# Pairwise field interaction: a matrix product per pair, times a second field

A Trainium2 kernel in Tile, and a series of changes to it. Each change is traced through the code, then its result is given.

The kernel walks 496 field pairs in half pairs of 512 batch columns: `first(u)` starts the products of a half on TensorE and `second` finishes it LAG steps later. The first 15 pairs use one float32 matmul per half; the others split weights and inputs into float32r parts, sum two products, scale them in PSUM on ScalarE and add a third product, which together give all four partial products. VectorE multiplies the PSUM result by the field `x_sb[j]`, and groups of four pairs (the first and the last group in parts) are stored from the ScalarE queue. Weight chunks of eight pairs pass through three slots of tag "w", which also hold field 0 once, and the `todo` list issues at most one `split_w` or `split_x` per pair on ScalarE and GpSimd, with the last subtract of `split_x` left to VectorE for the fields from 10 up. Slots and recorded dependencies order the engines, apart from a few kinds of instruction pairs declared independent.

## The reference

~~~python
import numpy as np
import jax
import jax.numpy as jnp
def _softmax(x, axis=-1):
    return jax.nn.softmax(x, axis=axis)
def _gelu(x):
    return jax.nn.gelu(x, approximate=True)
def _silu(x):
    return jax.nn.silu(x)
def _sigmoid(x):
    return jax.nn.sigmoid(x)
def _layernorm(x, axis=-1, eps=1e-5):
    m = jnp.mean(x, axis=axis, keepdims=True)
    v = jnp.var(x, axis=axis, keepdims=True)
    return (x - m) / jnp.sqrt(v + eps)
def _scatter_add(tgt, idx, src, axis=0):
    return tgt.at[idx].add(src)
def _segment_sum(src, seg, n):
    return jax.ops.segment_sum(src, seg, n)
kernel_name = 'mk_rec_standalone_d1_rec_d1349f'
def setup_inputs(seed: int = 0):
    np.random.seed(seed)
    _w = jnp.asarray
    def _rec_inputs():
        import jax
        import jax.numpy as jnp
        _rk = jax.random.key(seed)
        r_inputs = 7.22013e-05 + 1.00017 * jax.random.normal(jax.random.fold_in(_rk, 1), (1024, 32, 128), jnp.float32)
        return r_inputs
    r_inputs = _rec_inputs()
    def _L0_rec_setup():
        import jax, jax.numpy as jnp
        import numpy as np
        import itertools
        FIELD_SIZE = 32
        EMBED_SIZE = 128
        _pairs = np.array(list(itertools.combinations(range(FIELD_SIZE), 2)), dtype=np.int32)
        I_IDX = jnp.asarray(_pairs[:, 0])
        J_IDX = jnp.asarray(_pairs[:, 1])
        key = jax.random.key(seed)
        k1, k2 = jax.random.split(key)
        B = 2048
        P = FIELD_SIZE * (FIELD_SIZE - 1) // 2
        inputs = jax.random.normal(k1, (B, FIELD_SIZE, EMBED_SIZE), dtype=jnp.float32)
        W = jax.random.normal(k2, (P, EMBED_SIZE, EMBED_SIZE), dtype=jnp.float32) * (1.0 / np.sqrt(EMBED_SIZE))
        return {'inputs': inputs, 'W': W}
    _L0_rec_all = _L0_rec_setup()
    _L0_rec_in = {k: v for k, v in _L0_rec_all.items() if k in ('W', )}
    del _L0_rec_all
    return {
        "r_inputs": r_inputs,
        "L0_rec_W": _L0_rec_in["W"],
    }
def reference(r_inputs, L0_rec_W):
    import jax
    import jax.numpy as jnp
    def _L0_rec_ref(inputs, W):
        import jax, jax.numpy as jnp
        import numpy as np
        import itertools
        FIELD_SIZE = 32
        EMBED_SIZE = 128
        _pairs = np.array(list(itertools.combinations(range(FIELD_SIZE), 2)), dtype=np.int32)
        I_IDX = jnp.asarray(_pairs[:, 0])
        J_IDX = jnp.asarray(_pairs[:, 1])
        v_i = inputs[:, I_IDX, :]
        v_j = inputs[:, J_IDX, :]
        transformed = jnp.einsum('bpd,ped->bpe', v_i, W)
        return transformed * v_j
    y = _L0_rec_ref(r_inputs, L0_rec_W)
    return y
~~~

## The kernel

This version passes the check below.

~~~python
from contextlib import ExitStack
import concourse.bass as bass
import concourse.tile as tile
from concourse import mybir
from concourse._compat import with_exitstack
F32 = mybir.dt.float32
F32R = mybir.dt.float32r
ALU = mybir.AluOpType
P = 128
NF = 32
NQ = NF * (NF - 1) // 2
BT = 1024
HB = 512
WC = 2
WL = 8
OG = 4
EPS = 2.0**-12
NATIVE = 5
SHARED = 16
XDLAG = 10
LAG = 3
PB = 4
WB = 3
WLEAD = 12
XAFTER = 54
XLEAD = 5
XG = 4
NE = 14
ROWS = 8 * NE
WAPART = tuple(range(12, 62, 2))
BACK = 3
XAT = (313, 219, 141, 52)
OWAIT = 20
SLAG = 2
PB = 4
def _pairs():
    return [(i, j) for i in range(NF - 2, -1, -1) for j in range(i + 1, NF)]
@with_exitstack
def kernel_body(
    ctx: ExitStack,
    tc: tile.TileContext,
    xt: bass.AP,
    wt: bass.AP,
    out: bass.AP,
):
    nc = tc.nc
    pairs = _pairs()
    nchunk = NQ // WC
    xpool = ctx.enter_context(tc.tile_pool(name="x", bufs=1))
    spool = ctx.enter_context(tc.tile_pool(name="xs", bufs=2))
    rpool = ctx.enter_context(tc.tile_pool(name="wr", bufs=WB))
    wpool = ctx.enter_context(tc.tile_pool(name="ws", bufs=4))
    opool = ctx.enter_context(tc.tile_pool(name="o", bufs=1))
    ppool = ctx.enter_context(tc.tile_pool(name="ps", bufs=PB, space=bass.MemoryType.PSUM))
    x_sb = {}
    def load_x(f, pieces=1, eng=None):
        if f == 0:
            t = rpool.tile([P, WL, P], F32, tag="w", name="x_0").rearrange("p q e -> p (q e)")
        else:
            t = xpool.tile([P, BT], F32, tag=f"x{f}", name=f"x_{f}")
        s = BT // pieces
        for k in range(pieces):
            (eng or nc.sync).dma_start(out=t[:, k * s : (k + 1) * s], in_=xt[f, :, k * s : (k + 1) * s])
        x_sb[f] = t
    w_raw = {}
    mark = xpool.tile([32, 16], F32, tag="mark", name="mark")
    def move_on(k):
        nc.gpsimd.dma_start(out=mark[: 2 * k], in_=xt[0, : 2 * k, :16].rearrange("(b a) n -> a b n", a=k))
    def load_apart(dst, src):
        nc.gpsimd.dma_start(out=dst[:ROWS], in_=src[:ROWS].rearrange("(b a) m n -> a b m n", a=NE))
        nc.sync.dma_start(out=dst[ROWS:], in_=src[ROWS:])
    def load_group(k):
        t = xpool.tile([P, XG, BT], F32, tag=f"g{k}", name=f"x_g{k}")
        f = XG * k + 1
        nc.sync.dma_start(out=t, in_=xt[f : f + XG].rearrange("m d b -> (m d b)").rearrange("(d m b) -> d m b", m=XG, b=BT))
        for m in range(XG):
            x_sb[f + m] = t[:, m, :]
    def load_w(c, splits=(0, WL), eng=nc.sync):
        w_raw[c] = rpool.tile([P, WL, P], F32, tag="w", name=f"w_{c}")
        if c in WAPART:
            load_apart(w_raw[c], wt[c])
            return
        for a, b in zip(splits, splits[1:]):
            eng.dma_start(out=w_raw[c][:, a:b, :], in_=wt[c, :, a:b, :])
    scaled, taken, halved = {}, {}, {}
    def apart(inst, other, reason="the halves of a pair lie in two banks"):
        if other is not None:
            tc.declare_no_dep(inst.ins, other.ins, reason=reason)
    w_s, spent = {}, []
    def split_w(c, u):
        k = c * WC % WL
        raw = w_raw[c * WC // WL][:, k : k + WC, :].rearrange("p q e -> p (q e)")
        h, l, d = [wpool.tile([P, WC * P], F32R, tag=t, name=f"{t}_{c}") for t in ("wh", "wl", "wd")]
        halved[c] = nc.scalar.mul(h, raw, 1.0 - 2.0**-13)
        apart(halved[c], halved.get(c - 4), "one engine writes both, in order")
        nc.gpsimd.tensor_tensor(l, raw, h.bitcast(F32), ALU.subtract)
        nc.gpsimd.tensor_scalar(d, h.bitcast(F32), EPS, 1.0, ALU.mult, ALU.mult)
        nc.gpsimd.tensor_tensor(d, l.bitcast(F32), d.bitcast(F32), ALU.subtract)
        w_s[c] = (h, l, d)
        if (c + 1) * WC % WL == 0:
            spent.append(c * WC // WL)
    x_s = {}
    later = []
    def split_x(f, a, u):
        if a == 0:
            x_s[f] = [spool.tile([P, BT], F32R, tag=t, name=f"{t}_{f}") for t in ("xh", "xl", "xd")]
        s = slice(a, a + HB)
        h, l, d = [t[:, s] for t in x_s[f]]
        nc.scalar.mul(h, x_sb[f][:, s], 1.0 - 2.0**-13)
        nc.gpsimd.tensor_tensor(l, x_sb[f][:, s], h.bitcast(F32), ALU.subtract)
        nc.gpsimd.tensor_scalar(l, l.bitcast(F32), 1.0 / EPS, 1.0, ALU.mult, ALU.mult)
        if f > NF - 2 - NATIVE - SHARED:
            later.append((min(u + XDLAG, 2 * first_q[f] + LAG - 1), d, h.bitcast(F32), l.bitcast(F32)))
        else:
            nc.gpsimd.tensor_tensor(d, h.bitcast(F32), l.bitcast(F32), ALU.subtract)
    nq0 = NATIVE * (NATIVE + 1) // 2
    c0 = nq0 // WC
    first_q = {i: q for q, (i, j) in reversed(list(enumerate(pairs)))}
    todo = []
    for c in range(c0, nchunk):
        todo.append(((c - 3) * WC + 1, max(c * WC, nq0), lambda u, c=c: split_w(c, u)))
    for i in range(NF - 2 - NATIVE, -1, -1):
        for a in range(0, BT, HB):
            todo.append((first_q[i + 1] + 1 if i < NF - 3 - NATIVE else 2, first_q[i], lambda u, i=i, a=a: split_x(i, a, u)))
    todo.sort(key=lambda t: t[1])
    load_w(0, (0, 1, WL), nc.sync)
    load_x(NF - 2, pieces=2, eng=nc.scalar)
    load_x(NF - 1, pieces=2, eng=nc.scalar)
    load_x(NF - 3)
    load_x(NF - 4)
    load_w(1, eng=nc.sync)
    for f in range(NF - 5, NF - 4 - XLEAD, -1):
        load_x(f)
    load_w(2, eng=nc.sync)
    w_at = {}
    for c in range(WB, -(-NQ // WL)):
        free = (c - WB + 1) * WL if (c - WB) * WL < nq0 else 0
        early = 0 if XAFTER < c <= XAFTER + WB else WLEAD - 6
        if c not in WAPART:
            w_at[max(c * WL - 3 * WC - 5 - early, free)] = c
    x_at = XAFTER * WL - 11
    assert x_at not in w_at and len(w_at) == NQ // WL - WB - len(WAPART)
    back = []
    w_next = list(WAPART)
    ngroup = NF // XG // 2
    group_at = {q: k for k, q in enumerate(XAT)}
    assert all(q < first_q[XG * k + XG + 1] for q, k in group_at.items())
    until = {f"g{k}": q - OWAIT for q, k in group_at.items()}
    used = {t: n - 9 for n, t in enumerate(("s0", "s1", "s2", *sorted(until, reverse=True)))}
    def out_tile(g):
        t = min((t for t in used if (g + 1) * OG <= until.get(t, NQ + OG)), key=used.get)
        used[t] = g
        pool = xpool if t in until else opool
        return pool.tile([P, OG, BT], F32, tag=t, name=f"ot_{g}")
    ctx.enter_context(tc.manual_schedule())
    po, ots, stores = {}, {}, []
    def first(u):
        q, h = divmod(u, 2)
        i, c = pairs[q][0], q // WC
        r = slice(q % WC * P, (q % WC + 1) * P)
        s = slice(h * HB, (h + 1) * HB)
        if h == 0:
            po[q] = ppool.tile([P, BT], F32, tag="po", name=f"po_{q}")
        if q < nq0:
            nc.tensor.matmul(po[q][:, s], w_raw[q // WL][:, q % WL, :], x_sb[i][:, s], start=True, stop=True)
        else:
            for t in (0, 1):
                m = nc.tensor.matmul(po[q][:, s], w_s[c][t][:, r], x_s[i][t][:, s], start=t == 0, stop=t == 1)
                apart(m, scaled.get(u - 1) if h else None)
            scaled[u] = nc.scalar.mul(po[q][:, s], po[q][:, s], 1.0 + EPS)
            apart(scaled[u], taken.get(q - PB), "TensorE's products, which this waits for, have waited for it")
    def second(u):
        q, h = divmod(u, 2)
        i, j = pairs[q]
        r = slice(q % WC * P, (q % WC + 1) * P)
        s = slice(h * HB, (h + 1) * HB)
        if q >= nq0:
            m = nc.tensor.matmul(
                po[q][:, s], w_s[q // WC][2][:, r], x_s[i][2][:, s], start=False, stop=True, skip_group_check=True
            )
            apart(m, scaled[u ^ 1])
        g, k = divmod(q, OG)
        if k == 0 and h == 0:
            ots[g] = out_tile(g)
        if q >= NQ - 2:
            nc.vector.tensor_tensor(ots[g][:, k, s], po[q][:, s], x_sb[j][:, s], ALU.mult)
        elif h == 1:
            taken[q] = nc.vector.tensor_tensor(ots[g][:, k, :], po.pop(q), x_sb[j], ALU.mult)
        if q >= NQ - 2:
            stores.append((u + SLAG, out[g, :, k, s], ots[g][:, k, s]))
        elif g == 0 or q >= NQ - OG:
            if h == 1:
                stores.append((u + SLAG, out[g, :, k], ots[g][:, k]))
        elif k == OG - 1 and h == 1:
            stores.append((u + SLAG, out[g], ots[g]))
    for u in range(2 * NQ + LAG + SLAG):
        q = u // 2
        if u < 2 * NQ:
            i, j = pairs[q]
            if u % 2 == 0 and j == i + 1 and XG * ngroup < i - 2 - XLEAD:
                load_x(i - 2 - XLEAD)
            first(u)
            if u == 2 * nq0:
                move_on(5)
            if u % 2 == 0 and q in group_at:
                load_group(group_at[q])
            if u % 2 == 1 and q in w_at:
                load_w(w_at[q])
            if u % 2 == 0 and q in back:
                move_on(16 - NE if w_next else 13)
            if u == 2 * x_at + 1:
                load_x(0)
        if LAG <= u < 2 * NQ + LAG:
            second(u - LAG)
        while stores and stores[0][0] <= u - LAG:
            nc.scalar.dma_start(*stores.pop(0)[1:])
        if u % 2 == 1:
            ready = [t for t in todo if t[0] <= q]
            if ready:
                ready[0][2](u)
                todo.remove(ready[0])
        if w_next and (XAFTER if w_next[0] == XAFTER + 2 else w_next[0] - WB) in spent:
            load_w(w_next.pop(0))
            back.append(q + BACK)
        while later and later[0][0] <= u:
            nc.vector.tensor_tensor(*later.pop(0)[1:], ALU.subtract)
    assert not todo and not later and not stores
def kernel(**inputs):
    import numpy as _np
    import concourse.bacc as _bacc
    from concourse.bass_utils import run_bass_kernel_spmd as _run
    perm = _np.array([i * (2 * NF - 1 - i) // 2 + j - i - 1 for i, j in _pairs()])
    x = _np.asarray(inputs["r_inputs"])
    w = _np.asarray(inputs["L0_rec_W"])
    xt = _np.ascontiguousarray(x.transpose(1, 2, 0))
    for f in range(1, XG * 4, XG):
        xt[f : f + XG] = xt[f : f + XG].transpose(1, 0, 2).copy().reshape(XG, P, BT)
    wt = _np.ascontiguousarray(w[perm].reshape(NQ // WL, WL, P, P).transpose(0, 3, 1, 2))
    for c in WAPART:
        wt[c, :ROWS] = wt[c, :ROWS].reshape(NE, 8, WL, P).transpose(1, 0, 2, 3).reshape(ROWS, WL, P).copy()
    nc = _bacc.Bacc("TRN2", target_bir_lowering=False, num_devices=1, dynamic_dma_scratch_size=2048)
    arrays, args = {}, []
    for name, a in (("xt", xt), ("wt", wt)):
        arrays[f"in_{name}_dram"] = a
        args.append(nc.dram_tensor(f"in_{name}_dram", a.shape, mybir.dt.from_np(a.dtype), kind="ExternalInput").ap())
    args.append(nc.dram_tensor("out_0_dram", (-(-NQ // OG), P, OG, BT), F32, kind="ExternalOutput").ap())
    with tile.TileContext(nc) as tc:
        kernel_body(tc, *args)
    r = _run(nc, [arrays], core_ids=[0])
    got = r.results[0]["out_0_dram"]
    y = _np.empty((BT, NQ, P), _np.float32)
    y[:, perm, :] = got.transpose(3, 0, 2, 1).reshape(BT, -1, P)[:, :NQ]
    return y
~~~

## The check

Each version is built for the chip and then run in the instruction-level simulator with its race detector on. The run must end, and the outputs must be finite and agree with the reference within bounds. A version can fail by a data race (a PSUM bank conflict among them), a semaphore race, a deadlock, NaN or inf, wrong values, a read of memory that it has not written, or a refusal by the build. The simulator fills memory that was never written with NaN and refuses most reads of bytes that still belong to an earlier tile. Tile gives a tile its slot at its first write; tiles of one tag take their slots in the order in which the code first writes them, while other ready work may be reordered; a deadlock over slots is found when the kernel is built.

## Change 1, to the kernel above

~~~diff
--- before.py
+++ after.py
@@ -18,7 +18,7 @@
 NATIVE = 5
 SHARED = 16
 XDLAG = 10
-LAG = 3
+LAG = 2
 PB = 4
 WB = 3
 WLEAD = 12
@@ -27,7 +27,7 @@
 XG = 4
 NE = 14
 ROWS = 8 * NE
-WAPART = tuple(range(12, 62, 2))
+WAPART = (45, 47, 49, 51, 54, 58, 60)
 BACK = 3
 XAT = (313, 219, 141, 52)
 OWAIT = 20
@@ -86,7 +86,7 @@
     def apart(inst, other, reason="the halves of a pair lie in two banks"):
         if other is not None:
             tc.declare_no_dep(inst.ins, other.ins, reason=reason)
-    w_s, spent = {}, []
+    w_s = {}
     def split_w(c, u):
         k = c * WC % WL
         raw = w_raw[c * WC // WL][:, k : k + WC, :].rearrange("p q e -> p (q e)")
@@ -97,8 +97,6 @@
         nc.gpsimd.tensor_scalar(d, h.bitcast(F32), EPS, 1.0, ALU.mult, ALU.mult)
         nc.gpsimd.tensor_tensor(d, l.bitcast(F32), d.bitcast(F32), ALU.subtract)
         w_s[c] = (h, l, d)
-        if (c + 1) * WC % WL == 0:
-            spent.append(c * WC // WL)
     x_s = {}
     later = []
     def split_x(f, a, u):
@@ -136,12 +134,11 @@
     for c in range(WB, -(-NQ // WL)):
         free = (c - WB + 1) * WL if (c - WB) * WL < nq0 else 0
         early = 0 if XAFTER < c <= XAFTER + WB else WLEAD - 6
-        if c not in WAPART:
-            w_at[max(c * WL - 3 * WC - 5 - early, free)] = c
+        w_at[max(c * WL - 3 * WC - 5 - early, free)] = c
     x_at = XAFTER * WL - 11
-    assert x_at not in w_at and len(w_at) == NQ // WL - WB - len(WAPART)
+    assert x_at not in w_at and len(w_at) == NQ // WL - WB
+    w_q = {c: q for q, c in w_at.items()}
     back = []
-    w_next = list(WAPART)
     ngroup = NF // XG // 2
     group_at = {q: k for k, q in enumerate(XAT)}
     assert all(q < first_q[XG * k + XG + 1] for q, k in group_at.items())
@@ -206,8 +203,10 @@
                 load_group(group_at[q])
             if u % 2 == 1 and q in w_at:
                 load_w(w_at[q])
+                if w_at[q] in WAPART:
+                    back.append(q + BACK)
             if u % 2 == 0 and q in back:
-                move_on(16 - NE if w_next else 13)
+                move_on(16 - NE if q < w_q[WAPART[-1]] else 13)
             if u == 2 * x_at + 1:
                 load_x(0)
         if LAG <= u < 2 * NQ + LAG:
@@ -219,9 +218,6 @@
             if ready:
                 ready[0][2](u)
                 todo.remove(ready[0])
-        if w_next and (XAFTER if w_next[0] == XAFTER + 2 else w_next[0] - WB) in spent:
-            load_w(w_next.pop(0))
-            back.append(q + BACK)
         while later and later[0][0] <= u:
             nc.vector.tensor_tensor(*later.pop(0)[1:], ALU.subtract)
     assert not todo and not later and not stores
~~~

The change lowers LAG from 3 to 2, replaces WAPART with a shorter tuple, drops the spent and w_next mechanism, and issues every later load_w, with its move_on, from w_at. Two things are to be checked: whether each "w" slot's last readers are issued before the load that reuses it, x_0 included, and whether each "xd" half is written by the later queue before second multiplies with it.

`split_w(c)` is ready at q = 2c - 5 and due at 2c, or at 15 for c = 7. `todo` issues one item per q in due order, so each `split_w` goes out at its odd ready q and `split_x` halves from f = 23 on take even q. For k >= 2 the last readers of w_k, in `split_w(4k + 3)`, stand at q = 8k + 1; outside w_55 to w_57 `load_w(k + 3)` stands at 8k + 7. w_3 and w_4 load at 8 and 16, after the direct matmuls on w_0 and w_1 end at 7 and 14.

x_0 loads at 421, after w_52's readers at 417; w_55 at 429 and w_56 at 437 follow readers at 425 and 433. x_0 is read at 436 and 438, w_55 last at 441, before w_57 at 445 and w_58 at 447. Readers always come first.

For f >= 10 the subtract is due by step `2 * first_q[f] + LAG - 1`, here 2 * first_q[f] + 1, and due values never fall along `later`. `second` first multiplies at 2 * first_q[f] + 2. For f = 23 the halves are due at 55 and 57, the multiply at 58. Smaller f subtract inside `split_x`.

Verdict: it passes the check.

Result: the version passed the check.

## Change 2, to the kernel above

~~~diff
--- before.py
+++ after.py
@@ -51,7 +51,7 @@
     rpool = ctx.enter_context(tc.tile_pool(name="wr", bufs=WB))
     wpool = ctx.enter_context(tc.tile_pool(name="ws", bufs=4))
     opool = ctx.enter_context(tc.tile_pool(name="o", bufs=1))
-    ppool = ctx.enter_context(tc.tile_pool(name="ps", bufs=PB, space=bass.MemoryType.PSUM))
+    ppool = ctx.enter_context(tc.tile_pool(name="ps", bufs=8, space=bass.MemoryType.PSUM))
     x_sb = {}
     def load_x(f, pieces=1, eng=None):
         if f == 0:
~~~

The change sets the bufs of ppool to the literal 8 in place of PB, while each po tile stays [P, BT] and PB stays 4 elsewhere. Two things are to be checked: whether the slots that the "po" tag asks for fit in the PSUM banks, and whether apart(scaled[u], taken.get(q - PB)) drops only a dependency that other waits still enforce.

Each po tile is `[P, BT]` in F32, so it takes 1024 x 4 = 4096 bytes of every partition. The pool has the one tag "po", and a tag reserves `bufs` slots of its largest tile: 8 x 4096 = 32768 bytes per partition. The Trainium skill's page "PSUM — Partial Sum Buffer" gives a partition 8 banks of 2 KiB, which is 16384 bytes. A po tile covers two banks, one for each half of 512 columns, so eight slots ask for sixteen banks where eight exist. In the code's order at most three pairs are open at once with LAG = 3, but the reservation counts slots and not open pairs.

`apart(scaled[u], taken.get(q - PB))` names the multiply of pair q - 4, because PB is still 4. Eight slots used in turn would bring pair q to the slot of pair q - 8, so these two instructions would touch different banks and the call would drop no ordering that any byte needs. That place holds no fault. The pool itself cannot be placed in PSUM, and the build refuses it.

Verdict: the build refuses it.

Result: the version was refused by the build.

~~~text
ValueError: Not enough space for pool "ps" with 32 kb per partition, max_allocated=0 in MemoryType.PSUM. There was 8 banks left
  Pool allocated at kernel.py:54
  line 248, in kernel: kernel_body(tc, *args)
~~~

## Change 3, to the kernel above

~~~diff
--- before.py
+++ after.py
@@ -19,7 +19,6 @@
 SHARED = 16
 XDLAG = 10
 LAG = 3
-PB = 4
 WB = 3
 WLEAD = 12
 XAFTER = 54
@@ -32,7 +31,6 @@
 XAT = (313, 219, 141, 52)
 OWAIT = 20
 SLAG = 2
-PB = 4
 def _pairs():
     return [(i, j) for i in range(NF - 2, -1, -1) for j in range(i + 1, NF)]
 @with_exitstack
@@ -51,7 +49,7 @@
     rpool = ctx.enter_context(tc.tile_pool(name="wr", bufs=WB))
     wpool = ctx.enter_context(tc.tile_pool(name="ws", bufs=4))
     opool = ctx.enter_context(tc.tile_pool(name="o", bufs=1))
-    ppool = ctx.enter_context(tc.tile_pool(name="ps", bufs=PB, space=bass.MemoryType.PSUM))
+    ppool = ctx.enter_context(tc.tile_pool(name="ps", bufs=8, space=bass.MemoryType.PSUM))
     x_sb = {}
     def load_x(f, pieces=1, eng=None):
         if f == 0:
@@ -82,17 +80,12 @@
             return
         for a, b in zip(splits, splits[1:]):
             eng.dma_start(out=w_raw[c][:, a:b, :], in_=wt[c, :, a:b, :])
-    scaled, taken, halved = {}, {}, {}
-    def apart(inst, other, reason="the halves of a pair lie in two banks"):
-        if other is not None:
-            tc.declare_no_dep(inst.ins, other.ins, reason=reason)
     w_s, spent = {}, []
     def split_w(c, u):
         k = c * WC % WL
         raw = w_raw[c * WC // WL][:, k : k + WC, :].rearrange("p q e -> p (q e)")
         h, l, d = [wpool.tile([P, WC * P], F32R, tag=t, name=f"{t}_{c}") for t in ("wh", "wl", "wd")]
-        halved[c] = nc.scalar.mul(h, raw, 1.0 - 2.0**-13)
-        apart(halved[c], halved.get(c - 4), "one engine writes both, in order")
+        nc.scalar.mul(h, raw, 1.0 - 2.0**-13)
         nc.gpsimd.tensor_tensor(l, raw, h.bitcast(F32), ALU.subtract)
         nc.gpsimd.tensor_scalar(d, h.bitcast(F32), EPS, 1.0, ALU.mult, ALU.mult)
         nc.gpsimd.tensor_tensor(d, l.bitcast(F32), d.bitcast(F32), ALU.subtract)
@@ -159,33 +152,26 @@
         i, c = pairs[q][0], q // WC
         r = slice(q % WC * P, (q % WC + 1) * P)
         s = slice(h * HB, (h + 1) * HB)
-        if h == 0:
-            po[q] = ppool.tile([P, BT], F32, tag="po", name=f"po_{q}")
+        po[u] = ppool.tile([P, HB], F32, tag="po", name=f"po_{u}")
         if q < nq0:
-            nc.tensor.matmul(po[q][:, s], w_raw[q // WL][:, q % WL, :], x_sb[i][:, s], start=True, stop=True)
+            nc.tensor.matmul(po[u], w_raw[q // WL][:, q % WL, :], x_sb[i][:, s], start=True, stop=True)
         else:
             for t in (0, 1):
-                m = nc.tensor.matmul(po[q][:, s], w_s[c][t][:, r], x_s[i][t][:, s], start=t == 0, stop=t == 1)
-                apart(m, scaled.get(u - 1) if h else None)
-            scaled[u] = nc.scalar.mul(po[q][:, s], po[q][:, s], 1.0 + EPS)
-            apart(scaled[u], taken.get(q - PB), "TensorE's products, which this waits for, have waited for it")
+                nc.tensor.matmul(po[u], w_s[c][t][:, r], x_s[i][t][:, s], start=t == 0, stop=t == 1)
+            nc.scalar.mul(po[u], po[u], 1.0 + EPS)
     def second(u):
         q, h = divmod(u, 2)
         i, j = pairs[q]
         r = slice(q % WC * P, (q % WC + 1) * P)
         s = slice(h * HB, (h + 1) * HB)
         if q >= nq0:
-            m = nc.tensor.matmul(
-                po[q][:, s], w_s[q // WC][2][:, r], x_s[i][2][:, s], start=False, stop=True, skip_group_check=True
+            nc.tensor.matmul(
+                po[u], w_s[q // WC][2][:, r], x_s[i][2][:, s], start=False, stop=True, skip_group_check=True
             )
-            apart(m, scaled[u ^ 1])
         g, k = divmod(q, OG)
         if k == 0 and h == 0:
             ots[g] = out_tile(g)
-        if q >= NQ - 2:
-            nc.vector.tensor_tensor(ots[g][:, k, s], po[q][:, s], x_sb[j][:, s], ALU.mult)
-        elif h == 1:
-            taken[q] = nc.vector.tensor_tensor(ots[g][:, k, :], po.pop(q), x_sb[j], ALU.mult)
+        nc.vector.tensor_tensor(ots[g][:, k, s], po.pop(u), x_sb[j][:, s], ALU.mult)
         if q >= NQ - 2:
             stores.append((u + SLAG, out[g, :, k, s], ots[g][:, k, s]))
         elif g == 0 or q >= NQ - OG:
~~~

The change gives each half pair its own [P, HB] po tile out of eight, multiplies each half separately on VectorE, and removes PB, apart and every declared non-dependency. Two things are to be checked: whether eight "po" tiles fit PSUM and each slot's last reader precedes its reuse, and whether the start=False matmul in second adds to po[u] only after nc.scalar.mul has scaled it.

`ppool.tile([P, HB], F32, tag="po", ...)` is 512 x 4 = 2048 bytes per partition, one bank. Eight slots take 8 banks, exactly the PSUM of a partition. `first(u)` needs the slot of po_{u-8}, whose last reader is the VectorE multiply in `second(u - 8)`, issued at step u - 8 + LAG = u - 5. The scaling and third product of that half are also issued by then, so a wait for the slot points only at earlier work on every queue.

For a split pair two matmuls in `first(u)` write `po[u]`, with start on t = 0 only, and `nc.scalar.mul(po[u], po[u], 1.0 + EPS)` rewrites it. `second(u)` comes three steps later and writes the same tile with `start=False`; no declared non-dependency remains, so it waits for ScalarE.

By the Trainium skill's "PSUM — Partial Sum Buffer", ScalarE writes leave the has_written bits as they are, and a start matmul clears only its own bank. No other tile shares this bank before po_{u+8}. The bits are still set, so the third product is added to the scaled sum.

Verdict: it passes the check.

Result: the version passed the check.

## Change 4, on top of change 3

~~~diff
--- before.py
+++ after.py
@@ -80,7 +80,7 @@
             return
         for a, b in zip(splits, splits[1:]):
             eng.dma_start(out=w_raw[c][:, a:b, :], in_=wt[c, :, a:b, :])
-    w_s, spent = {}, []
+    w_s = {}
     def split_w(c, u):
         k = c * WC % WL
         raw = w_raw[c * WC // WL][:, k : k + WC, :].rearrange("p q e -> p (q e)")
@@ -90,8 +90,6 @@
         nc.gpsimd.tensor_scalar(d, h.bitcast(F32), EPS, 1.0, ALU.mult, ALU.mult)
         nc.gpsimd.tensor_tensor(d, l.bitcast(F32), d.bitcast(F32), ALU.subtract)
         w_s[c] = (h, l, d)
-        if (c + 1) * WC % WL == 0:
-            spent.append(c * WC // WL)
     x_s = {}
     later = []
     def split_x(f, a, u):
@@ -129,12 +127,11 @@
     for c in range(WB, -(-NQ // WL)):
         free = (c - WB + 1) * WL if (c - WB) * WL < nq0 else 0
         early = 0 if XAFTER < c <= XAFTER + WB else WLEAD - 6
-        if c not in WAPART:
-            w_at[max(c * WL - 3 * WC - 5 - early, free)] = c
+        w_at[max(c * WL - 3 * WC - 5 - early, free)] = c
     x_at = XAFTER * WL - 11
-    assert x_at not in w_at and len(w_at) == NQ // WL - WB - len(WAPART)
+    assert x_at not in w_at and len(w_at) == NQ // WL - WB
+    w_q = {c: q for q, c in w_at.items()}
     back = []
-    w_next = list(WAPART)
     ngroup = NF // XG // 2
     group_at = {q: k for k, q in enumerate(XAT)}
     assert all(q < first_q[XG * k + XG + 1] for q, k in group_at.items())
@@ -192,8 +189,10 @@
                 load_group(group_at[q])
             if u % 2 == 1 and q in w_at:
                 load_w(w_at[q])
+                if w_at[q] in WAPART:
+                    back.append(q + BACK)
             if u % 2 == 0 and q in back:
-                move_on(16 - NE if w_next else 13)
+                move_on(16 - NE if q < w_q[WAPART[-1]] else 13)
             if u == 2 * x_at + 1:
                 load_x(0)
         if LAG <= u < 2 * NQ + LAG:
@@ -205,9 +204,6 @@
             if ready:
                 ready[0][2](u)
                 todo.remove(ready[0])
-        if w_next and (XAFTER if w_next[0] == XAFTER + 2 else w_next[0] - WB) in spent:
-            load_w(w_next.pop(0))
-            back.append(q + BACK)
         while later and later[0][0] <= u:
             nc.vector.tensor_tensor(*later.pop(0)[1:], ALU.subtract)
     assert not todo and not later and not stores
~~~

The change drops spent and w_next, so that w_at places every later load_w, the WAPART ones included, and move_on is chosen by comparing q with w_q. Two things are to be checked: whether every gpsimd reader of a "w" slot's old tile is issued before the load_apart that reuses it, and whether the "w" slots around x_0 free up in the order the loads of w_54 to w_58 need.

`load_apart` puts rows up to ROWS = 112 on the gpsimd queue, which also carries the subtract in `split_w` that reads `raw`. `split_w(c)` is ready at q = 2c - 5 and due five later, or six for c = 7; `todo` issues one item per q in due order, with `split_w` ahead in a tie, so each goes out at its ready q. From w_2 on the last readers of w_k stand in `split_w(4k + 3)` at q = 8k + 1. For c in WAPART other than 56, `w_at` puts the load at 8c - 17, which for c = k + 3 is 8k + 7: w_12 loads at 79, after w_9's readers at 73. The gpsimd queue meets the readers before the load that waits for them.

Around x_0 the first writes come at q = 415 (w_54), 421 (x_0), 429, 437, 445 and 447 (w_55 to w_58). The first four follow the last readers of w_51, w_52, w_53 and w_54, at 409, 417, 425 and 433. `split_x(0, a, u)` reads x_0 at 436 and 438, and w_55 is last read at 441, so both slots are free of later readers before w_57 and w_58. No load waits on work behind it.

Verdict: it passes the check.

Result: the version passed the check.

## Change 5, on top of change 1

~~~diff
--- before.py
+++ after.py
@@ -32,7 +32,6 @@
 XAT = (313, 219, 141, 52)
 OWAIT = 20
 SLAG = 2
-PB = 4
 def _pairs():
     return [(i, j) for i in range(NF - 2, -1, -1) for j in range(i + 1, NF)]
 @with_exitstack
@@ -51,7 +50,7 @@
     rpool = ctx.enter_context(tc.tile_pool(name="wr", bufs=WB))
     wpool = ctx.enter_context(tc.tile_pool(name="ws", bufs=4))
     opool = ctx.enter_context(tc.tile_pool(name="o", bufs=1))
-    ppool = ctx.enter_context(tc.tile_pool(name="ps", bufs=PB, space=bass.MemoryType.PSUM))
+    ppool = ctx.enter_context(tc.tile_pool(name="ps", bufs=8, space=bass.MemoryType.PSUM))
     x_sb = {}
     def load_x(f, pieces=1, eng=None):
         if f == 0:
~~~

The change removes the second PB = 4 line and gives ppool a literal bufs=8, leaving the [P, BT] po tiles and the apart calls as they are. Two things are to be checked: whether the PB in taken.get(q - PB) is still defined and the dependency dropped there is enforced by other waits, and whether the "po" slots requested fit in the PSUM banks.

`PB = 4` also stands directly after `LAG = 2`, and the diff deletes only the line after `SLAG = 2`. The name is therefore still bound to 4, and `taken.get(q - PB)` looks up the multiply of pair q - 4. With eight slots used in turn, pair q would come to the slot of pair q - 8, so `scaled[u]` and `taken[q - 4]` would touch different banks. The call would drop nothing that protects a byte, and this place holds.

A po tile is still `[P, BT]` in F32, 1024 x 4 = 4096 bytes of each partition, with both halves in one tile. "po" is the only tag of ppool, and it reserves all of its slots: 8 x 4096 = 32768 bytes. The Trainium skill's page "PSUM — Partial Sum Buffer" gives each partition 16 KiB, in 8 banks of 2 KiB. Two banks per tile and eight slots make sixteen banks, twice the memory that exists. With LAG = 2 only two pairs are open at once in the code's order, but the reservation follows `bufs`. The pool cannot be placed, and the build refuses it.

Verdict: the build refuses it.

Result: the version was refused by the build.

~~~text
ValueError: Not enough space for pool "ps" with 32 kb per partition, max_allocated=0 in MemoryType.PSUM. There was 8 banks left
  Pool allocated at kernel.py:53
  line 243, in kernel: kernel_body(tc, *args)
~~~
